# TensorE score matmuls in the draining steps of the attention/routing pipeline

A Trainium2 kernel in raw Bass, reviewed for correctness before it was run.

## The reference

~~~python
import numpy as np
import jax
import jax.numpy as jnp
def _softmax(x, axis=-1):
    return jax.nn.softmax(x, axis=axis)
def _gelu(x):
    return jax.nn.gelu(x, approximate=True)
def _silu(x):
    return jax.nn.silu(x)
def _sigmoid(x):
    return jax.nn.sigmoid(x)
def _layernorm(x, axis=-1, eps=1e-05):
    m = jnp.mean(x, axis=axis, keepdims=True)
    v = jnp.var(x, axis=axis, keepdims=True)
    return (x - m) / jnp.sqrt(v + eps)
def _scatter_add(tgt, idx, src, axis=0):
    return tgt.at[idx].add(src)
def _segment_sum(src, seg, n):
    return jax.ops.segment_sum(src, seg, n)
kernel_name = 'mk_flamingo_gated_d1_seqx_r4_e060ec'
def setup_inputs(seed: int=0):
    np.random.seed(seed)
    _w = jnp.asarray
    def _rec_inputs():
        import jax
        import jax.numpy as jnp
        _rk = jax.random.key(seed)
        x = 7.22e-05 + 1 * jax.random.normal(jax.random.fold_in(_rk, 1), (32, 128, 512), jnp.float32)
        _lenS = 128 - jax.random.randint(jax.random.fold_in(_rk, 7), (32,), 0, max(1, 128 // 4) + 1, jnp.int32)
        _lenS2 = 128 - jax.random.randint(jax.random.fold_in(_rk, 8), (32,), 0, max(1, 128 // 4) + 1, jnp.int32)
        _ctx_512P = jax.random.normal(jax.random.fold_in(_rk, 11), (32, 16, 128), jnp.float32)
        _ctx_512c = jax.random.dirichlet(jax.random.fold_in(_rk, 511), 0.3 * jnp.ones((16,), jnp.float32), (32, 128))
        _ctx_512t = jnp.einsum('bsk,bkd->bsd', _ctx_512c, _ctx_512P)
        _ctx_512t = _ctx_512t * jax.lax.rsqrt(jnp.mean(jnp.square(_ctx_512t)) + 1e-12) * 0.953939
        ctx_512 = -0.000514642 + 1.00011 * (_ctx_512t + 0.3 * jax.random.normal(jax.random.fold_in(_rk, 611), (32, 128, 128), jnp.float32))
        _g = jax.random.normal(jax.random.fold_in(_rk, 9001), (2, 1), jnp.float32)
        _g = jnp.sign(_g) * jnp.maximum(jnp.abs(_g), 1.0) + (_g == 0) * 1.0
        g_xattn = _g[0]
        g_ffn = _g[1]
        return (x, ctx_512, g_xattn, g_ffn)
    x, ctx_512, g_xattn, g_ffn = _rec_inputs()
    def _L0_xattn_setup():
        import jax, jax.numpy as jnp
        import numpy as np
        import math
        NUM_Q_HEADS = 32
        NUM_KV_HEADS = 8
        key = jax.random.key(seed)
        k1, k2, k3 = jax.random.split(key, 3)
        B, S, E = (2, 512, 512)
        kv_E = NUM_KV_HEADS * (E // NUM_Q_HEADS)
        q = jax.random.normal(k1, (B, S, E), dtype=jnp.float32)
        k = jax.random.normal(k2, (B, S, kv_E), dtype=jnp.float32)
        v = jax.random.normal(k3, (B, S, kv_E), dtype=jnp.float32)
        return {'q': q, 'k': k, 'v': v}
    _L0_xattn_all = _L0_xattn_setup()
    _L0_xattn_in = {k: v for k, v in _L0_xattn_all.items() if k in ()}
    del _L0_xattn_all
    def _L0_ffn_setup():
        import jax, jax.numpy as jnp
        import numpy as np
        D = 512
        H_TOTAL = 2048
        E = 8
        K = 2
        HE = H_TOTAL // E
        B, S = (2, 512)
        key = jax.random.key(seed)
        ks = jax.random.split(key, 8)
        scale_up = 1.0 / np.sqrt(D)
        scale_dn = 1.0 / np.sqrt(HE)
        return {'x': jax.random.normal(ks[0], (B, S, D), dtype=jnp.float32), 'Wg1': jax.random.normal(ks[1], (E, D), dtype=jnp.float32) * 0.02, 'Wg2': jax.random.normal(ks[2], (E, E), dtype=jnp.float32) * 0.2, 'Wup': jax.random.uniform(ks[3], (E, HE, D), dtype=jnp.float32, minval=-scale_up, maxval=scale_up), 'bup': jax.random.uniform(ks[4], (E, HE), dtype=jnp.float32, minval=-scale_up, maxval=scale_up), 'Wdown': jax.random.uniform(ks[5], (E, D, HE), dtype=jnp.float32, minval=-scale_dn, maxval=scale_dn), 'bdown': jax.random.uniform(ks[6], (E, D), dtype=jnp.float32, minval=-scale_dn, maxval=scale_dn)}
    _L0_ffn_all = _L0_ffn_setup()
    _L0_ffn_in = {k: v for k, v in _L0_ffn_all.items() if k in ('Wg1', 'Wg2', 'Wup', 'bup', 'Wdown', 'bdown')}
    del _L0_ffn_all
    return {'x': x, 'ctx_512': ctx_512, 'g_xattn': g_xattn, 'g_ffn': g_ffn, 'L0_ffn_Wg1': _L0_ffn_in['Wg1'], 'L0_ffn_Wg2': _L0_ffn_in['Wg2'], 'L0_ffn_Wup': _L0_ffn_in['Wup'], 'L0_ffn_bup': _L0_ffn_in['bup'], 'L0_ffn_Wdown': _L0_ffn_in['Wdown'], 'L0_ffn_bdown': _L0_ffn_in['bdown']}
def reference(x, ctx_512, g_xattn, g_ffn, L0_ffn_Wg1, L0_ffn_Wg2, L0_ffn_Wup, L0_ffn_bup, L0_ffn_Wdown, L0_ffn_bdown):
    import jax
    import jax.numpy as jnp
    def _L0_xattn_ref(q, k, v):
        import jax, jax.numpy as jnp
        import numpy as np
        import math
        NUM_Q_HEADS = 32
        NUM_KV_HEADS = 8
        B, S, E = q.shape
        H, KV = (NUM_Q_HEADS, NUM_KV_HEADS)
        D = E // H
        G = H // KV
        scale = math.sqrt(D)
        qh = q.reshape(B, S, KV, G, D).transpose(0, 2, 3, 1, 4)
        kh = k.reshape(B, S, KV, D).transpose(0, 2, 1, 3)
        vh = v.reshape(B, S, KV, D).transpose(0, 2, 1, 3)
        scores = jnp.einsum('bkgsd,bktd->bkgst', qh, kh) / scale
        weights = jax.nn.softmax(scores, axis=-1)
        out = jnp.einsum('bkgst,bktd->bkgsd', weights, vh)
        return out.transpose(0, 3, 1, 2, 4).reshape(B, S, E)
    def _L0_ffn_ref(x, Wg1, Wg2, Wup, bup, Wdown, bdown):
        import jax, jax.numpy as jnp
        import numpy as np
        D = 512
        H_TOTAL = 2048
        E = 8
        K = 2
        HE = H_TOTAL // E
        B, S = (2, 512)
        Bd, Sd, Dd = x.shape
        T = Bd * Sd
        xt = x.reshape(T, Dd)
        logits = jnp.tanh(xt @ Wg1.T) @ Wg2.T
        _, top_idx = jax.lax.top_k(logits, K)
        top_logits = jnp.take_along_axis(logits, top_idx, axis=1)
        top_scores = jax.nn.softmax(top_logits.astype(jnp.float32), axis=1).astype(logits.dtype)
        rows = jnp.arange(T)[:, None]
        scores = jnp.zeros_like(logits).at[rows, top_idx].set(top_scores)
        up = jnp.einsum('td,ehd->teh', xt, Wup) + bup
        h = jax.nn.silu(up)
        down = jnp.einsum('teh,eoh->teo', h, Wdown) + bdown
        out = jnp.einsum('te,teo->to', scores, down)
        return out.reshape(Bd, Sd, Dd)
    x = x + jnp.tanh(g_xattn[0]) * _L0_xattn_ref(_layernorm(x, axis=-1), ctx_512, ctx_512)
    x = x + jnp.tanh(g_ffn[0]) * _L0_ffn_ref(_layernorm(x, axis=-1), L0_ffn_Wg1, L0_ffn_Wg2, L0_ffn_Wup, L0_ffn_bup, L0_ffn_Wdown, L0_ffn_bdown)
    return x
_drawn_inputs = setup_inputs
def setup_inputs(seed=0):
    import zlib
    import numpy as np
    out = dict(_drawn_inputs(seed))
    spreads = {}
    factors = {'L0_ffn_bup': 8.0, 'L0_ffn_bdown': 2.874}
    for name, (base, spread) in spreads.items():
        noise = np.random.default_rng([zlib.crc32(name.encode()), seed]).standard_normal(out[name].shape)
        drawn = base * np.exp(spread * noise) if base else spread * noise
        out[name] = jnp.asarray(drawn.astype(out[name].dtype))
    for name, factor in factors.items():
        out[name] = (out[name] * factor).astype(out[name].dtype)
    return out
~~~

## The kernel before

This version passed the check below.

Parts that the change does not touch are left out, as marked.

~~~python
import concourse.bass as bass
from concourse import mybir
from contextlib import ExitStack
F32 = mybir.dt.float32
F32R = mybir.dt.float32r
BF16 = mybir.dt.bfloat16
I32 = mybir.dt.int32
U32 = mybir.dt.uint32
ALU = mybir.AluOpType
ACT = mybir.ActivationFunctionType
X_AXIS = mybir.AxisListType.X
P = 128
B, S, D = 32, 128, 512
KV, G, HD = 8, 4, 16
H = KV * G
E, HE = 8, 256
DC, HC = D // P, HE // P
PAIRS = KV // 2
ROWS32 = 2 * HD
HALF = G * P
NA = 21
NB = B - NA
SPLIT = ((0, NA), (NA, NB))
REGION = tuple(P + n * S for _, n in SPLIT)
NTILES = tuple(2 * n + E - 1 for _, n in SPLIT)
TILE0 = (0, NTILES[0])
TILES = sum(NTILES)
ROWS = tuple(E * n for n in REGION)
WCHUNK = 512
WCOLS = E * (DC * HE + HC * D)
DOWN0 = E * DC * HE
EPS = 1e-5
TAB0 = 30
O_LOAD, O_NORM, O_S, O_ST, O_OUT, O_GATE, O_ROUTE, O_SLOT = range(8)
STEPS = B + O_SLOT
LOOP0 = 12
YRING = 3
RRING = 4
MIX0 = NTILES[0] + 9
RING = 4
# ... lines 41 to 56 left out
def split_at(b):
    return isinstance(b, int) and b >= NA
def part_of(t):
    return 1 if isinstance(t, int) and t >= NTILES[0] else 0
def mixed_at(s):
    return [m for m in range(NA) if isinstance(s, int) and MIX0 + m * (TILES + 2 - MIX0) // (NA - 1) == s]
def block_kernel(nc, x_d, ctx_d, gx_d, gf_d, wg1_d, wg2_d, w_d, bup_d, bdn_d, out_d):
    slots_d = [nc.dram_tensor(f"slots{i}", (ROWS[i], D), F32, kind="Internal").ap() for i in range(2)]
    y_d = [nc.dram_tensor(f"expert_out{i}", (NTILES[i] * P, D), F32, kind="Internal").ap() for i in range(2)]
    x2_d = nc.dram_tensor("x2_scratch", (B, S, D), F32, kind="Internal").ap()
    top = ExitStack()
    with top:
        def sb(name, shape, dt, stack=top):
            return stack.enter_context(nc.sbuf_tensor(name, shape, dt))
        def sem(name):
            return top.enter_context(nc.semaphore(name))
# ... lines 73 to 175 left out
        s_ps = top.enter_context(nc.psum_tensor("s_ps", [P, 2 * HALF], F32))
        st_ps = top.enter_context(nc.psum_tensor("st_ps", [P, 2 * HALF], F32))
        bank_q, bank_a, bank_b, bank_c = (top.enter_context(nc.psum_tensor(f"bank_{n}", [P, 512], F32)) for n in "qabc")
# ... lines 179 to 190 left out
        qt_done, kt_done, qt_copied, kt_copied = sem("qt_done"), sem("kt_done"), sem("qt_copied"), sem("kt_copied")
        s_done, max_done = sem("s_done"), sem("max_done")
        nm_hi, nm_lo, nmt_done, nmt_copied = sem("nm_hi"), sem("nm_lo"), sem("nmt_done"), sem("nmt_copied")
        st_done = [sem(f"st_done{i}") for i in range(2)]
# ... lines 195 to 234 left out
        def _(sp):
            def step(s, u):
# ... lines 237 to 249 left out
                if valid(b):
                    wait(sp, w_lo_done, b)
                    sp.dma_start(wst[:, :], w_d[bass.ds(b, 1), :, :].rearrange("a p n -> (a p) n")).then_inc(w_loaded, 16)
                if isinstance(s, int) and s == 2:
                    sp.wait_ge(const_ready, 24)
                    for i in range(2):
# ... lines 256 to 286 left out
            def tile_step(s, u, fresh):
                t, p = s - 4, u % 2
                if valid(t, TILES):
                    part = part_of(t)
                    sp.wait_ge(y_done, t + 1)
                    sp.dma_start(y_d[part][bass.ds((t - TILE0[part]) * P, P), :], y_sb[p][:, :]).then_inc(y_stored[p], 16)
                if isinstance(s, int) and s >= 40 and s < 40 + RRING:
                    if s == 40:
                        sp.wait_ge(scatter_over, 1)
# ... lines 296 to 430 left out
        def _(act):
# ... lines 432 to 440 left out
            def step(s, u):
# ... lines 442 to 490 left out
                if valid(b5):
                    if isinstance(b5, int) and b5 == 0:
                        act.wait_ge(pads_done, 32)
                    act.wait_ge(zt_done, b5 + 1)
# ... lines 495 to 507 left out
            def tile_step(s, u, fresh):
# ... lines 509 to 514 left out
                if valid(t, TILES):
# ... lines 516 to 518 left out
                    if t + RING < TILES:
                        n, part = t + RING, part_of(t + RING)
                        if n == NTILES[0]:
                            act.wait_ge(tab_done[1], 1)
                            act.wait_ge(scatter_over, 1)
                        row = act.value_load(tab_r[0:1, n:n + 1], min_val=0, max_val=ROWS[part] - P)
                        act.dma_start(z_s[n % RING][:, :], slots_d[part][bass.ds(row, P), :]
                                      ).then_inc(tile_loaded[n % RING], 16)
                t, p = s - 2, (u - 2) % 2
# ... lines 528 to 539 left out
        def _(dve):
# ... lines 541 to 567 left out
            def then(ins):
                step_of(ins)
                dve.wait_ge(tab_step, link[0])
            def tables(part, n):
                first, nb = SPLIT[part]
                nt, t0 = NTILES[part], TILE0[part]
                cols = slice(2 * first, 2 * (first + nb))
                ov = past[:, 0:E * nb].rearrange("p (e i) -> p e i", e=E)
# ... lines 576 to 579 left out
                if n == 0:
                    dve.wait_ge(run_done, first + nb)
                    step_of(v.tensor_tensor(count[:, :], run[part][:, :], ebase[part][:, :], ALU.subtract))
                    then(v.tensor_scalar(upto[:, :], e_diff[:, :], 0.0, None, ALU.is_le))
                if n == 1:
# ... lines 585 to 593 left out
                if n == 4:
                    then(v.tensor_reduce(tend[:, :], un, X_AXIS, ALU.add))
                    then(v.scalar_tensor_tensor(row0[:, :], tend[:, :], float(-P), run[part][:, :], ALU.mult, ALU.add))
                if n == 5:
                    step_of(v.tensor_copy(drop[:, 0:1], row0[:, 0:1]))
# ... lines 599 to 612 left out
                if n == 11:
                    v.scalar_tensor_tensor(tab_r[:, t0:t0 + nt], tile_r[:, 0:nt], row0[:, 0:1], live[:, 0:nt], ALU.add,
                                           ALU.mult).then_inc(tab_done[part], 1)
                    v.tensor_scalar(tab_e[:, t0:t0 + nt], tile_e[:, 0:nt], float(E - 1), None,
                                    ALU.min).then_inc(tab_done[part], 1)
                if n == 12:
                    dve.wait_ge(slotall_done, first + nb)
                    then(v.tensor_tensor(bv, slot_all[:, cols].unsqueeze(2).to_broadcast([P, 2 * nb, E]),
                                         ebase[part][:, :].unsqueeze(1).to_broadcast([P, 2 * nb, E]), ALU.is_ge))
                if n == 13:
                    then(v.tensor_tensor(bv, bv, drop[:, 0:E].unsqueeze(1).to_broadcast([P, 2 * nb, E]), ALU.mult))
# ... lines 624 to 639 left out
            def step(s, u):
                b0, p0_ = s - O_LOAD, (u - O_LOAD) % 2
                b1, p1_ = s - O_NORM, (u - O_NORM) % 2
                b2, p2_ = s - O_S, (u - O_S) % 2
                b3, p3_ = s - O_ST, (u - O_ST) % 2
                b4, q4 = s - O_OUT, (u - O_OUT) % RING
# ... lines 646 to 648 left out
                def maxima(j):
# ... lines 650 to 653 left out
                    v.tensor_reduce(out, s_ps[:, :].rearrange("s (r g c t) -> s r g c t", r=2, g=2, c=2),
                                    X_AXIS, ALU.max, negate=True).then_inc(max_done, 1)
                if valid(b3):
                    hi, lo = (nm_parts[:, :].rearrange("s (n c) -> s n c", c=HD)[:, :, j:j + 1] for j in range(2))
                    src = nmax[p3_][:, :].unsqueeze(2)
                    dve.wait_ge(max_done, 4 * b3 + 4)
                    wait(dve, nmt_done, b3)
                    v.tensor_copy(hi, src).then_inc(nm_hi, 1)
# ... lines 662 to 664 left out
                    maxima(0)
                if valid(b5):
                    weights_sum(b5, 1)
                if valid(b7):
                    dve.wait_ge(masks_done, 2 * b7 + 2)
                    v.tensor_tensor(m12[p7_][:, :], m1[p7_][:, :], m2[p7_][:, :], ALU.add).then_inc(m12_done, 1)
                if valid(b5):
                    attend(b5, q5, 1)
                if valid(b2):
                    maxima(1)
                if valid(b1):
                    dve.wait_ge(n_rs, b1 + 1)
                    wait(dve, qt_done, b1)
                    v.tensor_scalar(q_perm[:, :].rearrange("s (g k d) -> s k g d", g=G, d=HD),
                                    x_in[p1_][:, :].rearrange("s (k g d) -> s k g d", g=G, d=HD),
                                    mv_n[:, 0:1], rs_n[:, :], ALU.subtract, ALU.mult).then_inc(n_done, 1)
                if valid(b5):
                    dve.wait_ge(res_done, b5 + 1)
                    v.bn_stats(st_o[:, :], x_res[p5_][:, :]).then_inc(o_stats, 1)
                if valid(b5):
                    dve.wait_ge(o_stats, b5 + 1)
                if valid(b7):
                    dve.wait_ge(rank_done, b7 + 1)
                    wait(dve, run_done, b7)
                    so_far = run[int(split_at(b7))][:, :]
                    v.tensor_tensor(pos[:, :], bank_b[:, 0:E], so_far, ALU.add).then_inc(pos_done, 1)
                    v.tensor_tensor(so_far, so_far, bank_b[:, E:2 * E], ALU.add).then_inc(run_done, 1)
                if valid(b5):
                    v.bn_aggr(mv_o[:, :], st_o[:, :]).then_inc(o_mv, 1)
                if valid(b6):
                    dve.wait_ge(lg2_done, b6 + 1)
                    v.tensor_copy(lg_sb[p6_][:, :], bank_c[:, 0:E]).then_inc(lg_copied, 1)
                if valid(b2):
                    maxima(2)
                if valid(b7):
                    dve.wait_ge(pos_done, b7 + 1)
                    v.tensor_tensor_reduce(out=junk[:, 0:E], in0=m1[p7_][:, :], in1=pos[:, :], scale=1.0,
                                           scalar=0.0, op0=ALU.mult, op1=ALU.add,
                                           accum_out=slot_f[:, 0:1]).then_inc(slot_done, 1)
                    v.tensor_tensor_reduce(out=junk[:, E:2 * E], in0=m2[p7_][:, :], in1=pos[:, :], scale=1.0,
                                           scalar=0.0, op0=ALU.mult, op1=ALU.add,
                                           accum_out=slot_f[:, 1:2]).then_inc(slot_done, 1)
                if valid(b6):
                    dve.wait_ge(lg_copied, b6 + 1)
                if valid(b5):
                    dve.wait_ge(o_rs, b5 + 1)
                    v.tensor_scalar(z[q5][:, :], x_res[p5_][:, :], mv_o[:, 0:1], rs_o[:, :], ALU.subtract,
                                    ALU.mult).then_inc(z_done, 1)
                if valid(b6):
                    v.max(top8[:, :], lg_sb[p6_][:, :]).then_inc(top_done, 1)
                if valid(b4):
                    weights_sum(b4, 0)
                if valid(b7):
                    dve.wait_ge(slot_done, 2 * b7 + 2)
                    v.tensor_copy(slot_i[q7][:, :], slot_f[:, :]).then_inc(sloti_done, 1)
                    v.tensor_copy(slot_all[:, bass.ds(b7 * 2, 2)], slot_f[:, :]).then_inc(slotall_done, 1)
                if valid(b4):
                    attend(b4, q4, 0)
                if valid(b6):
                    dve.wait_ge(top_done, b6 + 1)
                    v.tensor_tensor(gap_all[:, bass.ds(b6, 1)], top8[:, 1:2], top8[:, 0:1],
                                    ALU.subtract).then_inc(gap_done, 1)
                    v.max_index(idx8[:, :], top8[:, :], lg_sb[p6_][:, :]).then_inc(idx_done, 1)
                if valid(b2):
                    maxima(3)
                if valid(b0):
                    dve.wait_ge(x_loaded[p0_], ring2(b0, p0_))
                    v.bn_stats(st_n[:, :], x_in[p0_][:, :]).then_inc(n_stats, 1)
                if valid(b0):
                    dve.wait_ge(n_stats, b0 + 1)
                if valid(b6):
                    dve.wait_ge(idx_done, b6 + 1)
                    v.tensor_copy(idxf[:, :], idx8[:, 0:2]).then_inc(idxf_done, 1)
                if valid(b0):
                    v.bn_aggr(mv_n[:, :], st_n[:, :]).then_inc(n_mv, 1)
                if valid(b6):
                    dve.wait_ge(idxf_done, b6 + 1)
                    v.tensor_scalar(m1[p6_][:, :], e_diff[:, 0:E], idxf[:, 0:1], None,
                                    ALU.is_equal).then_inc(masks_done, 1)
                    v.tensor_scalar(m2[p6_][:, :], e_diff[:, 0:E], idxf[:, 1:2], None,
                                    ALU.is_equal).then_inc(masks_done, 1)
                if isinstance(s, int) and s >= TAB0:
                    for n in range(3 * (s - TAB0), min(3 * (s - TAB0) + 3, 15)):
                        tables(0, n)
            pipeline(dve, step, STEPS, LOOP0, NA + O_SLOT, RING)
            dve.wait_ge(run_done, B)
            dve.wait_ge(w_lo_done, B)
            dve.drain().then_inc(phase1_over, 1)
            dve.wait_ge(phase1_over, 4)
            dve.wait_ge(tab_done[0], 2)
            expert = {}
            def tile_step(s, u, fresh):
                if s - 2 == NTILES[0]:
                    dve.wait_ge(tab_done[1], 2)
                if valid(s - 2, TILES):
                    expert[s - 2] = expert_of(dve, s - 2)
                t, p = s - 3, (u - 3) % 2
                if valid(t, TILES):
                    dve.wait_ge(hh_done, t + 1)
                    wait(dve, dn_done, t - 1)
                    v.tensor_tensor(hl[p][:, :], bank[4 + p][:, 0:HE], hh[p][:, :].bitcast(F32),
                                    ALU.subtract).then_inc(hl_done, 1)
                t, p = s - 1, (u - 1) % 2
                if valid(t, TILES):
                    dve.wait_ge(zh_done, t + 1)
                    wait(dve, up_done, t - 1)
                    v.tensor_tensor(zl[p][:, :], bank[p][:, :], zh[p][:, :].bitcast(F32),
                                    ALU.subtract).then_inc(zl_done, 1)
                t, p = s - 2, (u - 2) % 2
                if valid(t, TILES):
                    if t == 0:
                        dve.wait_ge(bup_loaded, 16)
                    dve.wait_ge(up_done, t + 1)
                    wait(dve, tanh_done, t - 1)
                    v.tensor_tensor(u_sb[p][:, :], bank[2 + p][:, 0:HE], bup[:, bass.ds(expert[t] * HE, HE)],
                                    ALU.add).then_inc(u_done, 1)
                t, p = s - 4, u % 2
                if valid(t, TILES):
                    if t == 0:
                        dve.wait_ge(bdn_loaded, 16)
                    dve.wait_ge(dn_done, t + 1)
                    wait(dve, y_stored[p], ring2(t - 2, p))
                    v.scalar_tensor_tensor(y_sb[p][:, :], bank[6 + p][:, :], 0.5, bdn[:, bass.ds(expert[t] * D, D)],
                                           ALU.mult, ALU.add).then_inc(y_done, 1)
                t, p = s - 2, (u - 2) % 2
                if valid(t, TILES):
                    dve.wait_ge(tanh_done, t + 1)
                    wait(dve, ht_done, t - 1)
                    v.scalar_tensor_tensor(t_sb[p][:, :], t_sb[p][:, :], 1.0, u_sb[p][:, :], ALU.add,
                                           ALU.mult).then_inc(h_done, 1)
                if s == 6:
                    tables(0, 15)
                if 8 <= s < 12:
                    weights_of_choices(s - 8)
                if 14 <= s < 30:
                    tables(1, s - 14)
                for m in mixed_at(s - 1):
                    dve.wait_ge(scaled, m + 1)
                    dve.wait_ge(y1_loaded[m % YRING], 16 * (m // YRING + 1))
                    v.scalar_tensor_tensor(y1[m % YRING][:, :], y1[m % YRING][:, :], coef[0][:, m:m + 1],
                                           y2[m % YRING][:, :], ALU.mult, ALU.add).then_inc(mix1, 1)
            tile_pipeline(dve, tile_step)
            for i in range(NB):
                m = NA + i
                dve.wait_ge(r_late_in[i], 16)
                dve.wait_ge(y1_late_in[i], 16)
                v.scalar_tensor_tensor(r_late[i][:, :], y1_late[i][:, :], coef[0][:, m:m + 1], r_late[i][:, :],
                                       ALU.mult, ALU.add).then_inc(late1, 1)
                dve.wait_ge(late1, i + 1)
                dve.wait_ge(y2_late_in[i], 16)
                v.scalar_tensor_tensor(r_late[i][:, :], y2_late[i][:, :], coef[1][:, m:m + 1], r_late[i][:, :],
                                       ALU.mult, ALU.add).then_inc(late2, 1)
        @block.tensor
        def _(pe):
            t_ = nc.tensor
            pe.wait_ge(const_ready, 24)
            pe.wait_ge(const_dma, 64)
            pe.wait_ge(pick_done, 2)
            def step(s, u):
                b1, p1_ = s - O_NORM, (u - O_NORM) % 2
                b2, r2 = s - O_S, (u - O_S) % RING
                b3, p3_, r3 = s - O_ST, (u - O_ST) % 2, (u - O_ST) % RING
                b4, p4_, r4 = s - O_OUT, (u - O_OUT) % 2, (u - O_OUT) % RING
                b5, q5 = s - O_GATE, (u - O_GATE) % RING
                b6 = s - O_ROUTE
                b7, p7_ = s - O_SLOT, (u - O_SLOT) % 2
                ends = isinstance(s, int)
                def weighted_sum(b, r, grp):
                    pe.wait_ge(exp_done[grp], 2 * b + 2)
                    pe.wait_ge(v_done, b + 1)
                    wait(pe, o_copied, 2 * b + grp)
                    for j in range(4):
                        k = 4 * grp + j
                        last = t_.matmul(bank_a[32 * j:32 * j + 32, :], v_aug[r][:, 32 * k:32 * k + 32],
                                         probs[:, k * G * S:(k + 1) * G * S], start=True, stop=True,
                                         tile_position=(0, 32 * j))
                    last.then_inc(pv_done, 1)
                def rows_back(b, grp):
                    pe.wait_ge(o_copied, 2 * b + grp + 1)
                    for g_ in range(G):
                        last = t_.transpose(bank_b[:, P * g_:P * g_ + P], o_sb[:, S * g_:S * g_ + S], ident_f[:, :])
                    last.then_inc(on_done, 1)
                def scores(j):
                    half, i = j // 2, j % 2
                    b, r, p = (b4, r4, p4_) if half == 0 else (b3, r3, p3_)
                    over = 1 - half
                    def part(gg):
                        for rr in range(2):
                            row, g_ = ROWS32 * (2 * half + rr), 2 * i + gg
                            last = t_.matmul(s_ps[:, HALF * rr + 2 * P * gg:HALF * rr + 2 * P * (gg + 1)],
                                             q_t[r2][row:row + ROWS32, P * g_:P * (g_ + 1)],
                                             k_t[r2][row:row + ROWS32, :], start=True, stop=True,
                                             tile_position=(row, 0))
                        return last
                    if valid(b2):
                        if j == 0:
                            pe.wait_ge(qt_copied, b2 + 1)
                            pe.wait_ge(kt_copied, 2 * b2 + 2)
                        wait(pe, max_done, 4 * b2 + j)
                        part(0)
                    if valid(b):
                        if i == 1:
                            pe.wait_ge(exp_done[over], 2 * b + 1)
                        elif over == 1:
                            pe.wait_ge(exp_done[0], 2 * b + 2)
                        elif valid(b - 1):
                            pe.wait_ge(exp_done[1], 2 * b)
                        if over == 0 and i == 0:
                            pe.wait_ge(nmt_copied, b + 1)
                        for rr in range(2):
                            row = ROWS32 * (2 * over + rr)
                            t_.matmul(st_ps[:, HALF * rr:HALF * (rr + 1)],
                                      k_t[r][row:row + ROWS32, P * i:P * (i + 1)],
                                      q_t[r][row:row + ROWS32, :], start=True, stop=False, tile_position=(row, 0))
                    if valid(b2):
                        part(1).then_inc(s_done, 1)
                    if valid(b):
                        for rr in range(2):
                            row = ROWS32 * (2 * over + rr)
                            last = t_.matmul(st_ps[:, HALF * rr:HALF * (rr + 1)], pick[i][row:row + ROWS32, :],
                                             nm_t[p][row:row + ROWS32, :], start=False, stop=True,
                                             tile_position=(row, 0))
                        last.then_inc(st_done[over], 1)
                scores(0)
                if valid(b6):
                    pe.wait_ge(zt_copied, b6 + 1)
                    for c in range(DC):
                        last = t_.matmul(bank_c[0:E, 0:S], wg1[:, c * E:(c + 1) * E], z_t[:, P * c:P * c + P],
                                         start=(c == 0), stop=(c == DC - 1))
                    last.then_inc(lg1_done, 1)
                if valid(b3):
                    pe.wait_ge(nm_lo, b3 + 1)
                    pe.wait_ge(qt_copied, b2 + 1 if valid(b2) else B)
                    for g_ in range(G):
                        last = t_.transpose(bank_q[:, :].bitcast(BF16)[:, P * g_:P * g_ + P],
                                            nm_parts[:, P * g_:P * g_ + P], ident_b[:, :])
                    last.then_inc(nmt_done, 1)
                if valid(b4):
                    weighted_sum(b4, r4, 0)
                scores(1)
                if valid(b7):
                    pe.wait_ge(m12_done, b7 + 1)
                    pe.wait_ge(att_done, 2 * b5 + 2 if valid(b5) else 2 * B)
                    t_.matmul(bank_b[:, 0:E], before[:, :], m12[p7_][:, :], start=True, stop=True)
                    t_.matmul(bank_b[:, E:2 * E], ones_b[:, :], m12[p7_][:, :], start=True,
                              stop=True).then_inc(rank_done, 1)
                if valid(b6):
                    pe.wait_ge(th_done, b6 + 1)
                    t_.matmul(bank_c[:, 0:E], th_sb[:, :], wg2[:, :], start=True, stop=True).then_inc(lg2_done, 1)
                scores(2)
                if valid(b4):
                    if valid(b7):
                        pe.wait_ge(run_done, b7 + 1)
                    elif valid(b5):
                        pe.wait_ge(att_done, 2 * b5 + 2)
                    rows_back(b4, 0)
                    weighted_sum(b4, r4, 1)
                if valid(b1):
                    pe.wait_ge(c_loaded[p1_], ring2(b1, p1_))
                    if valid(b6):
                        pe.wait_ge(lg_copied, b6 + 1)
                    elif valid(b5 - 1 if ends else 0):
                        pe.wait_ge(zt_copied, b5)
                    t_.transpose(bank_c[:, 0:P], c_in[p1_][:, :], ident_f[:, :]).then_inc(kt_done, 1)
                    pe.wait_ge(n_done, b1 + 1)
                    if valid(b3):
                        pe.wait_ge(nmt_copied, b3 + 1)
                    elif valid(b2):
                        pe.wait_ge(qt_copied, b2 + 1)
                    for g_ in range(G):
                        last = t_.transpose(bank_q[:, P * g_:P * g_ + P], q_perm[:, P * g_:P * g_ + P], ident_f[:, :])
                    last.then_inc(qt_done, 1)
                scores(3)
                if valid(b5):
                    pe.wait_ge(z_done, b5 + 1)
                    if valid(b1):
                        pe.wait_ge(kt_copied, 2 * b1 + 2)
                    elif valid(b6):
                        pe.wait_ge(lg_copied, b6 + 1)
                    for c in range(DC):
                        last = t_.transpose(bank_c[:, P * c:P * c + P], z[q5][:, P * c:P * c + P], ident_f[:, :])
                    last.then_inc(zt_done, 1)
                if valid(b4):
                    pe.wait_ge(att_done, 2 * b4 + 1)
                    rows_back(b4, 1)
            pipeline(pe, step, STEPS, LOOP0, NA + O_SLOT, RING)
            pe.drain().then_inc(phase1_over, 1)
            pe.wait_ge(phase1_over, 4)
            pe.wait_ge(tab_done[0], 2)
            expert = [None, None]
            def tile_step(s, u, fresh):
                expert[1] = expert[0]
                if isinstance(s, int) and s - 2 == NTILES[0]:
                    pe.wait_ge(tab_done[1], 2)
                if valid(s - 2, TILES):
                    expert[0] = expert_of(pe, s - 2)
                t, p, r = s - 1, (u - 1) % 2, (u - 1) % RING
                if valid(t, TILES):
                    pe.wait_ge(tile_loaded[r], ring4(t, r, 16))
                    for c in range(DC):
                        last = t_.transpose(bank[p][:, P * c:P * c + P], z_s[r][:, P * c:P * c + P], ident_f[:, :])
                    last.then_inc(ft_done, 1)
                t, p = s - 3, (u - 3) % 2
                if valid(t, TILES):
                    pe.wait_ge(h_done, t + 1)
                    for c in range(HC):
                        last = t_.transpose(bank[4 + p][:, P * c:P * c + P], t_sb[p][:, P * c:P * c + P], ident_f[:, :])
                    last.then_inc(ht_done, 1)
                t, p = s - 2, (u - 2) % 2
                if valid(t, TILES):
                    pe.wait_ge(zl_done, t + 1)
                    o = bank[2 + p][:, 0:HE]
                    for c in range(DC):
                        cols = bass.ds(expert[0] * (DC * HE) + c * HE, HE)
                        t_.matmul(o, zh[p][:, P * c:P * c + P], w_hi[:, cols], start=(c == 0), stop=False)
                        t_.matmul(o, zh[p][:, P * c:P * c + P], w_lo[:, cols], start=False, stop=False)
                        last = t_.matmul(o, zl[p][:, P * c:P * c + P], w_hi[:, cols], start=False, stop=(c == DC - 1))
                    last.then_inc(up_done, 1)
                t, p = s - 3, (u - 3) % 2
                if valid(t, TILES):
                    if fresh:
                        expert[1] = expert_of(pe, t)
                    wait(pe, y_done, t - 1)
                    pe.wait_ge(hl_done, t + 1)
                    for c in range(HC):
                        cols = bass.ds(expert[1] * (HC * D) + (DOWN0 + c * D), D)
                        o = bank[6 + p][:, :]
                        t_.matmul(o, hh[p][:, P * c:P * c + P], w_hi[:, cols], start=(c == 0), stop=False)
                        t_.matmul(o, hh[p][:, P * c:P * c + P], w_lo[:, cols], start=False, stop=False)
                        last = t_.matmul(o, hl[p][:, P * c:P * c + P], w_hi[:, cols], start=False, stop=(c == HC - 1))
                    last.then_inc(dn_done, 1)
            tile_pipeline(pe, tile_step)
_INS = ["x", "ctx_512", "g_xattn", "g_ffn", "wg1", "wg2", "w", "bup", "bdn"]
def kernel(x, ctx_512, g_xattn, g_ffn, L0_ffn_Wg1, L0_ffn_Wg2, L0_ffn_Wup, L0_ffn_bup, L0_ffn_Wdown, L0_ffn_bdown):
    import numpy as np
    import concourse.bacc as bacc
    from concourse.bass_utils import run_bass_kernel_spmd
    wup, wdown = np.asarray(L0_ffn_Wup), np.asarray(L0_ffn_Wdown)
    up = wup.reshape(E, HE, DC, P).transpose(3, 0, 2, 1).reshape(P, DOWN0)
    down = wdown.reshape(E, D, HC, P).transpose(3, 0, 2, 1).reshape(P, WCOLS - DOWN0)
    w = np.concatenate([up, down], axis=1).reshape(P, WCOLS // WCHUNK, WCHUNK).transpose(1, 0, 2)
    data = {
        "x": x, "ctx_512": ctx_512, "g_xattn": g_xattn, "g_ffn": g_ffn,
        "wg1": np.asarray(L0_ffn_Wg1).reshape(E, DC, P).transpose(2, 1, 0).reshape(P, DC * E),
        "wg2": np.asarray(L0_ffn_Wg2).T,
        "w": w,
        "bup": np.asarray(L0_ffn_bup).reshape(1, E * HE),
        "bdn": np.asarray(L0_ffn_bdown).reshape(1, E * D),
    }
    nc = bacc.Bacc("TRN2", target_bir_lowering=False, num_devices=1)
    arrays, args = {}, []
    for name in _INS:
        a = np.ascontiguousarray(data[name])
        arrays[f"in_{name}"] = a
        args.append(nc.dram_tensor(f"in_{name}", a.shape, mybir.dt.from_np(a.dtype), kind="ExternalInput").ap())
    out = nc.dram_tensor("out", (B, S, D), F32, kind="ExternalOutput").ap()
    block_kernel(nc, *args, out)
    r = run_bass_kernel_spmd(nc, [arrays], core_ids=[0])
    return r.results[0]["out"]
~~~

## The change

In the last steps of phase 1 there are no batches left to score, so TensorE has little to do before the expert tiles begin. The change repeats the score matmuls in those steps, using the `q_t` and `k_t` ring entries still resident and writing into the now idle `s_ps` banks, and nobody consumes the results. One wait on `max_done` makes sure the last real scores have been read first. The aim is to keep the array busy, so that its clock is still up when the tile phase starts.

~~~diff
--- before.py
+++ after.py
@@ -861,8 +861,12 @@
                             pe.wait_ge(qt_copied, b2 + 1)
                             pe.wait_ge(kt_copied, 2 * b2 + 2)
                         wait(pe, max_done, 4 * b2 + j)
                         part(0)
+                    elif ends and s >= B + O_S:
+                        if j == 0:
+                            pe.wait_ge(max_done, 4 * B)
+                        part(0)
                     if valid(b):
                         if i == 1:
                             pe.wait_ge(exp_done[over], 2 * b + 1)
                         elif over == 1:
@@ -877,8 +881,10 @@
                                       k_t[r][row:row + ROWS32, P * i:P * (i + 1)],
                                       q_t[r][row:row + ROWS32, :], start=True, stop=False, tile_position=(row, 0))
                     if valid(b2):
                         part(1).then_inc(s_done, 1)
+                    elif ends and s >= B + O_S:
+                        part(1)
                     if valid(b):
                         for rr in range(2):
                             row = ROWS32 * (2 * over + rr)
                             last = t_.matmul(st_ps[:, HALF * rr:HALF * (rr + 1)], pick[i][row:row + ROWS32, :],
~~~

## The check

The check is the build for the chip, then a run in the instruction-level simulator with its race detector on. The run must end, and the outputs must be finite and agree with the reference within bounds. The ways it can end:

A. it passes
B. a data race: two accesses to the same memory (SBUF, PSUM or DRAM) that nothing orders, a PSUM bank conflict among them
C. a semaphore race: a wait that different increments can meet, or an increment or clear that is not ordered with a wait and can change what the wait sees
D. deadlock or hang: instructions wait on each other for ever, whether the build finds the cycle, the simulator stops, or the run times out
E. NaN or inf turns up in an output or on the way
F. wrong values: finite, but they differ from the reference by more than the check allows
G. a read of memory that was never written or still holds another tile's data, or an access out of bounds
H. the build refuses the kernel: no space, an operand or instruction that the hardware rules do not allow, or a check of the builder such as low-precision accumulation
I. the chip stops the program with an error

## The review, before the run

**When the new branches run.** `STEPS` is 32 + 7 = 39 and `b2 = s - 2`, so `valid(b2)` ends at s = 33. The branch `ends and s >= B + O_S` needs s >= 34, so it covers s = 34 to 38. `split_at` answers only for integer batches, and the loop is given `NA + O_SLOT` = 28, so these steps should be unrolled with an integer `s`. Prologue steps (s < 2) fail the second test. A register-valued `s` fails `ends`.

**`s_ps`, TensorE writes against VectorE reads.** The only visible reader is `maxima`, whose `tensor_reduce` increments `max_done` four times per batch. Over 32 batches that is 128, which equals `4 * B`. `dve.wait_ge(max_done, 4 * b3 + 4)` at b3 = 31 already relies on 128. The new wait stands at j = 0 of s = 34, before the first extra write. No later `maxima` exists, so j = 1..3 need no wait against VectorE.

**Deadlock.** The 128th increment is `maxima(3)` in VectorE's step 33. It needs TensorE's `scores(3)` of step 33, which precedes the new wait. The VectorE work ahead of it, such as `attend(b4, q4, 0)` and the b6 and b7 work, needs TensorE results from step 33 or earlier. A steady step waits at its j = 0 for `4 * b2`, which is the same dependency one step back. No cycle appears.

**Semaphore counts.** The extra `part(1)` has no `then_inc(s_done, 1)`, so `s_done` still ends at 128. No new increment exists anywhere, and `max_done` only grows.

**`q_t`, `k_t`.** `r2` is 0, 1, 2, 3, 0 for s = 34 to 38, so these entries hold batches 28 to 31 and then 28 again. Step 33 waited for `qt_copied` 32 and `kt_copied` 64, so every copy is ordered before the reads. `b1` is invalid from s = 33, so nothing refills the rings. The slices match the real scores, so nothing unwritten is read.

**Phase boundary.** The `bank` list and any SBUF reuse are in omitted lines. TensorE signals with `pe.drain().then_inc(phase1_over, 1)` after its last extra matmul, and the visible phase 2 code waits for `phase1_over` 4. A hidden early load into space shared with `q_t` or `k_t`, ordered by something tighter, would be exposed. No shown line suggests one.

**Accumulation.** `HALF` is 512 fp32, one bank, so `s_ps` and `st_ps` use separate banks. The extra matmuls' `start=True` clears bits only in `s_ps`. The open `st_ps` groups, `stop=False` then the `pick` matmul, were already interleaved with `part(1)`. Extra scores feed no output, so values and bounds are unchanged.

**Least trusted place.** Real scores have a `max_done` wait between j = 1 and j = 2, where row tiles 0/32 give way to 64/96 on the same two banks. The extra ones do not. Within a step the b7 rank matmuls, which use the full array, stand between them, since b7 is valid through s = 38.

From step 37's `scores(3)` to step 38's `scores(0)` nothing stands between, because b4, b5 and b1 are all invalid and the wait is already met. Rows 64 and 0 both write bank 0, and rows 96 and 32 both write bank 1. The Trainium skill's PSUM page says row tiles may not write one bank at once and that a chip reports a collision. That is a real silicon hazard.

The check, however, is a simulator run. TensorE writes to PSUM in program order, and the passing kernel already leaves same-bank writes (`bank_b[:, 0:E]` and `[:, E:2 * E]`) and accumulation chains without waits. A detector that models concurrent row tiles, or flags unread overwrites by one engine, would report a race here.

**Build.** Operand shapes and tile positions are those already accepted. No allocation is added.

Chances: A 0.81, B 0.10, C 0.01, D 0.03, E 0.01, F 0.01, G 0.01, H 0.01, I 0.01.

Forecast: A

## The result

The version failed with a data race.

~~~text
PsumBankConflict: PSUM bank conflict (core 0): PE WRITE(s_ps) and the earlier PE WRITE(s_ps) both use PSUM bank 0, partitions 0-31, and nothing orders them: the earlier instruction is PE instruction #2099 and engine PE is only synchronized with PE instructions through #2090. PSUM collision: two Tensor Engine matmuls from different row tiles (stationary operands at SBUF partitions 0 and 64, tiling mode 32x128) write the same PSUM bank quadrant (partitions 0-127 and 0-127) without ordering. The PE array runs different row tiles of one tiling mode concurrently; on trn2 this is NRT error 1004 (PSUM_COLLISION) at 4 or more fp32 columns per matmul and silently wrong sums at 1-2 columns. Order the two with a semaphore wait, or put them on different banks. (neuron-cc's scheduler fences such pairs, in a pass concourse does not run; Tile serializes the accesses to each PSUM bank.)
Prior Instruction I-10604 :  PE Matmult out=[dt.float32@s_ps_set+256:[[1024, 128], [1, 256]]] in=[dt.float32@k_t0_set:[[256, 32], [1, 256]], dt.float32@q_t0_set+384:[[512, 32], [1, 128]]] start_tensor_calc=True stop_tensor_calc=True tile_size=(32, 128) tile_position=(0, 0) 
Current Instruction I-10614 :  PE Matmult out=[dt.float32@s_ps_set:[[1024, 128], [1, 256]]] in=[dt.float32@k_t0_set+16384:[[256, 32], [1, 256]], dt.float32@q_t0_set+32768:[[512, 32], [1, 128]]] start_tensor_calc=True stop_tensor_calc=True tile_size=(32, 128) tile_position=(64, 0) 
~~~

## The repair

A later version passed the same check. Against the failing version:

~~~diff
--- before.py
+++ after.py
@@ -856,40 +856,34 @@
                                              k_t[r2][row:row + ROWS32, :], start=True, stop=True,
                                              tile_position=(row, 0))
                         return last
                     if valid(b2):
                         if j == 0:
                             pe.wait_ge(qt_copied, b2 + 1)
                             pe.wait_ge(kt_copied, 2 * b2 + 2)
                         wait(pe, max_done, 4 * b2 + j)
                         part(0)
-                    elif ends and s >= B + O_S:
-                        if j == 0:
-                            pe.wait_ge(max_done, 4 * B)
-                        part(0)
                     if valid(b):
                         if i == 1:
                             pe.wait_ge(exp_done[over], 2 * b + 1)
                         elif over == 1:
                             pe.wait_ge(exp_done[0], 2 * b + 2)
                         elif valid(b - 1):
                             pe.wait_ge(exp_done[1], 2 * b)
                         if over == 0 and i == 0:
                             pe.wait_ge(nmt_copied, b + 1)
                         for rr in range(2):
                             row = ROWS32 * (2 * over + rr)
                             t_.matmul(st_ps[:, HALF * rr:HALF * (rr + 1)],
                                       k_t[r][row:row + ROWS32, P * i:P * (i + 1)],
                                       q_t[r][row:row + ROWS32, :], start=True, stop=False, tile_position=(row, 0))
                     if valid(b2):
                         part(1).then_inc(s_done, 1)
-                    elif ends and s >= B + O_S:
-                        part(1)
                     if valid(b):
                         for rr in range(2):
                             row = ROWS32 * (2 * over + rr)
                             last = t_.matmul(st_ps[:, HALF * rr:HALF * (rr + 1)], pick[i][row:row + ROWS32, :],
                                              nm_t[p][row:row + ROWS32, :], start=False, stop=True,
                                              tile_position=(row, 0))
                         last.then_inc(st_done[over], 1)
                 scores(0)
                 if valid(b6):
@@ -899,30 +893,30 @@
                                          start=(c == 0), stop=(c == DC - 1))
                     last.then_inc(lg1_done, 1)
                 if valid(b3):
                     pe.wait_ge(nm_lo, b3 + 1)
                     pe.wait_ge(qt_copied, b2 + 1 if valid(b2) else B)
                     for g_ in range(G):
                         last = t_.transpose(bank_q[:, :].bitcast(BF16)[:, P * g_:P * g_ + P],
                                             nm_parts[:, P * g_:P * g_ + P], ident_b[:, :])
                     last.then_inc(nmt_done, 1)
-                if valid(b4):
-                    weighted_sum(b4, r4, 0)
                 scores(1)
                 if valid(b7):
                     pe.wait_ge(m12_done, b7 + 1)
                     pe.wait_ge(att_done, 2 * b5 + 2 if valid(b5) else 2 * B)
                     t_.matmul(bank_b[:, 0:E], before[:, :], m12[p7_][:, :], start=True, stop=True)
                     t_.matmul(bank_b[:, E:2 * E], ones_b[:, :], m12[p7_][:, :], start=True,
                               stop=True).then_inc(rank_done, 1)
                 if valid(b6):
                     pe.wait_ge(th_done, b6 + 1)
                     t_.matmul(bank_c[:, 0:E], th_sb[:, :], wg2[:, :], start=True, stop=True).then_inc(lg2_done, 1)
+                if valid(b4):
+                    weighted_sum(b4, r4, 0)
                 scores(2)
                 if valid(b4):
                     if valid(b7):
                         pe.wait_ge(run_done, b7 + 1)
                     elif valid(b5):
                         pe.wait_ge(att_done, 2 * b5 + 2)
                     rows_back(b4, 0)
                     weighted_sum(b4, r4, 1)
                 if valid(b1):
~~~

## Which parts matter

Each of these was run through the same check:

- only the part of the repair at lines 865 to 868 (from `elif ends and s >= B + O_S:`) of the failing version: failed with a data race ("PsumBankConflict: PSUM bank conflict (core 0): PE WRITE(s_ps) and the earlier DVE READ(s_ps) both use PSUM bank 0, partitions 0-31, and nothing orders them: the earlier instruction is DVE instruction #944 and engine PE is only synchronized with DVE instructions through #941. Two engines may not access one 2048-byte PSUM bank within the same 32-partition quadrant at the same time, reads included and whether or not their bytes overlap (here partitions 0-127 on DVE and 0-127 on PE): the bank is one single-ported RAM per partition and the hardware does not a")
- only the part of the repair at lines 908 to 909 (from `if valid(b4):`) of the failing version: deadlocked ("DeadlockException: Deadlock detected! / simulate(): machine quiescent with 20 timeline(s) still parked — deadlock: /   core 0 I-1669: parked on SemWait { wait: SyncWait { sync_type: semaphore, id: 134, ant_name: Some("pv_done"), wait_mode: sem_ge_imm, wait_value: Some(1), wait_reg: None }, receive_overhead_ns: 8 }")
- only the part of the repair at lines 920 to 920 (from `scores(2)`) of the failing version: failed with a data race ("PsumBankConflict: PSUM bank conflict (core 0): Activation READ(bank_a) and the earlier PE WRITE(bank_a) both use PSUM bank 5, partitions 0-31, and nothing orders them: the earlier instruction is PE instruction #84 and engine Activation is only synchronized with PE instructions through #83. Two engines may not access one 2048-byte PSUM bank within the same 32-partition quadrant at the same time, reads included and whether or not their bytes overlap (here partitions 0-31 on PE and 0-127 on Activation): the bank is one single-ported RAM per partition and th")
- the repair without its part at lines 885 to 886 (from `elif ends and s >= B + O_S:`) of the failing version: failed with a data race ("PsumBankConflict: PSUM bank conflict (core 0): PE WRITE(s_ps) and the earlier DVE READ(s_ps) both use PSUM bank 0, partitions 0-31, and nothing orders them: the earlier instruction is DVE instruction #944 and engine PE is only synchronized with DVE instructions through #941. Two engines may not access one 2048-byte PSUM bank within the same 32-partition quadrant at the same time, reads included and whether or not their bytes overlap (here partitions 0-127 on DVE and 0-127 on PE): the bank is one single-ported RAM per partition and the hardware does not a")
- the repair without its part at lines 908 to 909 (from `if valid(b4):`) of the failing version: failed with a data race ("PsumBankConflict: PSUM bank conflict (core 0): Activation READ(bank_a) and the earlier PE WRITE(bank_a) both use PSUM bank 5, partitions 0-31, and nothing orders them: the earlier instruction is PE instruction #84 and engine Activation is only synchronized with PE instructions through #83. Two engines may not access one 2048-byte PSUM bank within the same 32-partition quadrant at the same time, reads included and whether or not their bytes overlap (here partitions 0-31 on PE and 0-127 on Activation): the bank is one single-ported RAM per partition and th")
- the repair without its part at lines 920 to 920 (from `scores(2)`) of the failing version: deadlocked ("DeadlockException: Deadlock detected! / simulate(): machine quiescent with 20 timeline(s) still parked — deadlock: /   core 0 I-1669: parked on SemWait { wait: SyncWait { sync_type: semaphore, id: 134, ant_name: Some("pv_done"), wait_mode: sem_ge_imm, wait_value: Some(1), wait_reg: None }, receive_overhead_ns: 8 }")

## Why

**The pair in the message.** Both instructions are score matmuls added by the change. The earlier one, I-10604, writes `s_ps` from column 256, reads `q_t0` at column 384 and has `tile_position=(0, 0)`.

In `part(gg)` that is row 0, `rr` = 0, `gg` = 1 and `g_` = 3, so `i` = 1 and `half` = 0. It is the first matmul of `part(1)` in `scores(1)`.

The later one, I-10614, writes `s_ps` from column 0. Its `k_t0` offset is 16384 = 64 × 256, so it starts at partition 64, with `g_` = 0. That is the first matmul of `part(0)` in `scores(2)`. Both write bank 0, from row tiles 0 and 64.

**Which trip.** Ring entry 0 belongs to s = 34 and s = 38 among the extra steps (32 % 4 and 36 % 4).

At s = 34 the code between the two emits the second `part(1)` matmul, two `pick` matmuls, two waits and two rank matmuls, then one wait and one `wg2` matmul. That is nine instructions, and the numbers differ by ten. At s = 38 only five would stand between. If each wait and matmul takes one number, the trip is s = 34.

The last ordered instruction, #2090, fits the same step. If only matmuls and transposes are counted, #2090 is the transpose that carries `nmt_done`. After it come four `weighted_sum` matmuls, two of `part(0)` and two of `st_ps`, and then #2099.

**What is missing.** A real score has `wait(pe, max_done, 4 * b2 + j)` at every `j` and `part(1).then_inc(s_done, 1)`. The maximum of scores `j - 1` therefore finishes before scores `j` are issued.

This orders TensorE against VectorE, and it also orders TensorE against its own matmuls on another row tile. (The `s_done` wait inside `maxima` is in omitted lines.)

The added branches wait only at `j == 0`, and their `part(1)` signals nothing. The waits on `m12_done`, `att_done` and `th_done` that lie between cover TensorE only through #2090. Program order does not count, because different row tiles of one tiling mode run concurrently.

`scores(0)` and `scores(1)` share rows 0 and 32, so the step from `j` = 1 to `j` = 2 is the first change of row tile on the `s_ps` banks after the wait at `j` = 0.

**The repair.** Deleting both `elif ends and s >= B + O_S:` branches removes every unordered write. This is a cure and not a silencing, but the extra matmuls are gone.

The runs show that the second deletion is needed once the first is made. The reverse, the first branch kept and the second deleted, was not run; by the code its `part(0)` would still change row tile on one bank without a wait.
- With only the first branch removed, the run fails on TensorE writing `s_ps` against a VectorE read. The wait `pe.wait_ge(max_done, 4 * B)` went with that branch, while `part(1)` stayed.
- The repair without the second deletion fails with the same message.

Moving `weighted_sum(b4, r4, 0)` below the `wg2` matmul has nothing to do with the fault. Dropping the old call alone deadlocks on `pv_done`. Adding the new call alone issues the sum twice and races on `bank_a`. Those runs show only that the two halves belong together. Deleting the two branches without the move gives back the kernel before, which passed.

**Not settled.** A version that keeps the extra matmuls could try a completed-matmul semaphore waited on at each change of row tile (`j` = 2, and `j` = 0 of the next step), different banks for different row tiles, or the same row tile throughout. None of these was run. The tool stopped at the first pair, so later pairs such as `scores(3)` of s = 37 against `scores(0)` of s = 38 were not reported.

## On a chip

It can do harm on a chip: the Trainium skill's page "PSUM — Partial Sum Buffer" says that two TensorE writes from different row tiles of one tiling mode into one bank and quadrant raise error 1004 at 4 or more fp32 columns, and these matmuls write 256. Whether the reported pair would really overlap is not shown, since other matmuls stand between, but in the printed code only the already met wait on `max_done`, and no matmul, stands between `scores(3)` of s = 37 and `scores(0)` of s = 38. The lost values would not matter, because nothing reads them; the harm would be the error status.

## The review in hindsight

The review found the cause and chose another letter. It wrote that the real scores have a `max_done` wait between j = 1 and j = 2 and "The extra ones do not", and it named the row tiles and the skill's rule. It gave B only 0.10.

Two steps went wrong. "Within a step the b7 rank matmuls, which use the full array, stand between them" took intervening matmuls for an ordering. Tracing the visible waits was the test: the extra `part(1)` increments nothing, and no wait between the two rests on a later TensorE increment such as the `st_done` of the `pick` matmuls (the message gives #2090 as the last instruction covered).

Then "The check, however, is a simulator run" set the hazard aside on the precedent of `bank_b[:, 0:E]` and `[:, E:2 * E]`. Those matmuls use operands over the whole array and no `tile_position`, so they are not different row tiles and say nothing about this pair. The check names a race detector, and case B names PSUM bank conflicts.

The line "j = 1..3 need no wait against VectorE" is true, but that wait had a second task, ordering TensorE against itself. The reported pair lies inside a step; the review trusted the boundary from 37 to 38 least.

## What to carry to other kernels

When matmuls of one tiling mode with different `tile_position` rows write one PSUM bank and quadrant, ask which wait or explicit drain orders each change of row tile, since program order on TensorE is not enough. A wait that seems to protect a reader on another engine may also be what separates two TensorE writes, so when code is copied without its consumer, check what the dropped wait and increment were ordering. Do not take other matmuls or waits in between for an ordering: check whether one of those waits depends on the completion of the earlier matmul, or of a TensorE matmul, transpose or drain after it. Dummy work whose result nobody reads still has to obey the bank rules.
